# Final residual add for early groups 4, 6 and 7 moved from accumulating GpSimd DMAs to the Vector engine, with x2 reloaded into freed SBUF and stored by the SP queue

A Trainium2 kernel in raw Bass, reviewed for correctness before it was run.

## The reference

~~~python
import numpy as np
import jax
import jax.numpy as jnp
def _softmax(x, axis=-1):
    return jax.nn.softmax(x, axis=axis)
def _gelu(x):
    return jax.nn.gelu(x, approximate=True)
def _silu(x):
    return jax.nn.silu(x)
def _sigmoid(x):
    return jax.nn.sigmoid(x)
def _layernorm(x, axis=-1, eps=1e-05):
    m = jnp.mean(x, axis=axis, keepdims=True)
    v = jnp.var(x, axis=axis, keepdims=True)
    return (x - m) / jnp.sqrt(v + eps)
def _scatter_add(tgt, idx, src, axis=0):
    return tgt.at[idx].add(src)
def _segment_sum(src, seg, n):
    return jax.ops.segment_sum(src, seg, n)
kernel_name = 'mk_sandwich_d1_jaxref_r4_b545b0'
def setup_inputs(seed: int=0):
    np.random.seed(seed)
    _w = jnp.asarray
    def _L0_attn_setup():
        import jax, jax.numpy as jnp
        import numpy as np
        B, S, D = (4, 1024, 512)
        THETA = 10000.0
        LN_EPS = 1e-05
        def _layernorm(x, w, b):
            mu = jnp.mean(x, axis=-1, keepdims=True)
            var = jnp.mean(jnp.square(x - mu), axis=-1, keepdims=True)
            return (x - mu) * jax.lax.rsqrt(var + LN_EPS) * w + b
        def _rope_half(x):
            rot_dim = x.shape[-1] // 2
            seq = x.shape[-2]
            inv_freq = 1.0 / THETA ** (jnp.arange(0, rot_dim, 2, dtype=jnp.float32) / rot_dim)
            freqs = jnp.arange(seq, dtype=jnp.float32)[:, None] * inv_freq[None, :]
            freqs = jnp.repeat(freqs, 2, axis=-1)
            cos, sin = (jnp.cos(freqs), jnp.sin(freqs))
            xl, xr = (x[..., :rot_dim], x[..., rot_dim:])
            x1, x2 = (xl[..., 0::2], xl[..., 1::2])
            rh = jnp.stack((-x2, x1), axis=-1).reshape(xl.shape)
            return jnp.concatenate([xl * cos + rh * sin, xr], axis=-1)
        def _cos_sim(x):
            return x / jnp.linalg.norm(x, axis=-1, keepdims=True)
        key = jax.random.key(seed)
        k0, k1, k2 = jax.random.split(key, 3)
        X = jax.random.normal(k0, (B, S, D), jnp.float32)
        ln_w = jnp.ones((D,), jnp.float32)
        ln_b = jnp.zeros((D,), jnp.float32)
        W_in = jax.random.normal(k1, (D, 3 * D), jnp.float32) * D ** (-0.5)
        b_in = jnp.zeros((3 * D,), jnp.float32)
        W_out = jax.random.normal(k2, (D, D), jnp.float32) * D ** (-0.5)
        b_out = jnp.zeros((D,), jnp.float32)
        return {'X': X, 'ln_w': ln_w, 'ln_b': ln_b, 'W_in': W_in, 'b_in': b_in, 'W_out': W_out, 'b_out': b_out}
    _L0_attn_in = _L0_attn_setup()
    def _L0_ffn_setup():
        import jax, jax.numpy as jnp
        import numpy as np
        K = 2
        def gelu(v):
            return jax.nn.gelu(v, approximate=False)
        key = jax.random.key(seed)
        ks = jax.random.split(key, 10)
        B, S, D, H, E = (4, 512, 512, 256, 8)
        SH = 2 * H
        u = lambda k_, shape, b: jax.random.uniform(k_, shape, jnp.float32, -b, b)
        return {'x': jax.random.normal(ks[0], (B, S, D), jnp.float32), 'gate_w': u(ks[1], (D, E), 1.0 / D), 'w1': u(ks[2], (E, D, H), 1.0 / D), 'b1': u(ks[3], (E, H), 1.0 / np.sqrt(D)), 'w2': u(ks[4], (E, H, D), 1.0 / H), 'b2': u(ks[5], (E, D), 1.0 / np.sqrt(H)), 'shared_w1': u(ks[6], (D, SH), 1.0 / D), 'shared_b1': u(ks[7], (SH,), 1.0 / np.sqrt(D)), 'shared_w2': u(ks[8], (SH, D), 1.0 / SH), 'shared_b2': u(ks[9], (D,), 1.0 / np.sqrt(SH))}
    _L0_ffn_in = _L0_ffn_setup()
    _d = {'L0_attn_X': _L0_attn_in['X'], 'L0_attn_ln_w': _L0_attn_in['ln_w'], 'L0_attn_ln_b': _L0_attn_in['ln_b'], 'L0_attn_W_in': _L0_attn_in['W_in'], 'L0_attn_b_in': _L0_attn_in['b_in'], 'L0_attn_W_out': _L0_attn_in['W_out'], 'L0_attn_b_out': _L0_attn_in['b_out'], 'L0_ffn_gate_w': _L0_ffn_in['gate_w'], 'L0_ffn_w1': _L0_ffn_in['w1'], 'L0_ffn_b1': _L0_ffn_in['b1'], 'L0_ffn_w2': _L0_ffn_in['w2'], 'L0_ffn_b2': _L0_ffn_in['b2'], 'L0_ffn_shared_w1': _L0_ffn_in['shared_w1'], 'L0_ffn_shared_b1': _L0_ffn_in['shared_b1'], 'L0_ffn_shared_w2': _L0_ffn_in['shared_w2'], 'L0_ffn_shared_b2': _L0_ffn_in['shared_b2']}
    _x0 = _d['L0_attn_X']
    _d['L0_attn_X'] = jax.random.normal(jax.random.fold_in(jax.random.key(seed), 1), (2, 2048, 512), dtype=_x0.dtype)
    del _x0
    return _d
def reference(L0_attn_X, L0_attn_ln_w, L0_attn_ln_b, L0_attn_W_in, L0_attn_b_in, L0_attn_W_out, L0_attn_b_out, L0_ffn_gate_w, L0_ffn_w1, L0_ffn_b1, L0_ffn_w2, L0_ffn_b2, L0_ffn_shared_w1, L0_ffn_shared_b1, L0_ffn_shared_w2, L0_ffn_shared_b2):
    def _L0_attn_ref(X, ln_w, ln_b, W_in, b_in, W_out, b_out):
        import jax, jax.numpy as jnp
        import numpy as np
        B, S, D = (4, 1024, 512)
        THETA = 10000.0
        LN_EPS = 1e-05
        def _layernorm(x, w, b):
            mu = jnp.mean(x, axis=-1, keepdims=True)
            var = jnp.mean(jnp.square(x - mu), axis=-1, keepdims=True)
            return (x - mu) * jax.lax.rsqrt(var + LN_EPS) * w + b
        def _rope_half(x):
            rot_dim = x.shape[-1] // 2
            seq = x.shape[-2]
            inv_freq = 1.0 / THETA ** (jnp.arange(0, rot_dim, 2, dtype=jnp.float32) / rot_dim)
            freqs = jnp.arange(seq, dtype=jnp.float32)[:, None] * inv_freq[None, :]
            freqs = jnp.repeat(freqs, 2, axis=-1)
            cos, sin = (jnp.cos(freqs), jnp.sin(freqs))
            xl, xr = (x[..., :rot_dim], x[..., rot_dim:])
            x1, x2 = (xl[..., 0::2], xl[..., 1::2])
            rh = jnp.stack((-x2, x1), axis=-1).reshape(xl.shape)
            return jnp.concatenate([xl * cos + rh * sin, xr], axis=-1)
        def _cos_sim(x):
            return x / jnp.linalg.norm(x, axis=-1, keepdims=True)
        h = _layernorm(X, ln_w, ln_b)
        qkv = h @ W_in + b_in
        Q, K, V = jnp.split(qkv, 3, axis=-1)
        Q = _rope_half(Q)
        K = _rope_half(K)
        A = jnp.sum(_cos_sim(K) * V, axis=-2)
        Y = A[:, None, :] * Q
        Y = Y @ W_out + b_out
        return Y + X
    def _L0_ffn_ref(x, gate_w, w1, b1, w2, b2, shared_w1, shared_b1, shared_w2, shared_b2):
        import jax, jax.numpy as jnp
        import numpy as np
        K = 2
        def gelu(v):
            return jax.nn.gelu(v, approximate=False)
        B, S, D = x.shape
        E = gate_w.shape[1]
        xf = x.reshape(-1, D)
        logits = xf @ gate_w
        top_logits, top_idx = jax.lax.top_k(logits, K)
        top_gates = jax.nn.softmax(top_logits, axis=-1)
        gates = jnp.sum(jax.nn.one_hot(top_idx, E, dtype=xf.dtype) * top_gates[..., None], axis=1)
        h = gelu(jnp.einsum('nd,edh->neh', xf, w1) + b1)
        out_e = jnp.einsum('neh,ehd->ned', h, w2) + b2
        routed = jnp.einsum('ne,ned->nd', gates, out_e)
        shared = gelu(xf @ shared_w1 + shared_b1) @ shared_w2 + shared_b2
        return (routed + shared).reshape(B, S, D)
    x = L0_attn_X
    x = x + _layernorm(_L0_attn_ref(_layernorm(x, axis=-1), L0_attn_ln_w, L0_attn_ln_b, L0_attn_W_in, L0_attn_b_in, L0_attn_W_out, L0_attn_b_out), axis=-1)
    x = x + _layernorm(_L0_ffn_ref(_layernorm(x, axis=-1), L0_ffn_gate_w, L0_ffn_w1, L0_ffn_b1, L0_ffn_w2, L0_ffn_b2, L0_ffn_shared_w1, L0_ffn_shared_b1, L0_ffn_shared_w2, L0_ffn_shared_b2), axis=-1)
    return x
_drawn_inputs = setup_inputs
def setup_inputs(seed=0):
    import zlib
    import numpy as np
    out = dict(_drawn_inputs(seed))
    spreads = {'L0_attn_ln_w': (1.0, 0.2),
     'L0_attn_ln_b': (0.0, 0.1),
     'L0_attn_b_in': (0.0, 0.1),
     'L0_attn_b_out': (0.0, 0.1)}
    factors = {'L0_ffn_w1': 8.0,
     'L0_ffn_b1': 8.0,
     'L0_ffn_w2': 8.0,
     'L0_ffn_shared_w1': 8.0,
     'L0_ffn_shared_b1': 8.0,
     'L0_ffn_shared_w2': 8.0}
    for name, (base, spread) in spreads.items():
        noise = np.random.default_rng([zlib.crc32(name.encode()), seed]).standard_normal(out[name].shape)
        drawn = base * np.exp(spread * noise) if base else spread * noise
        out[name] = jnp.asarray(drawn.astype(out[name].dtype))
    for name, factor in factors.items():
        out[name] = (out[name] * factor).astype(out[name].dtype)
    return out
~~~

## The kernel before

This version passed the check below.

Parts that the change does not touch are left out, as marked.

~~~python
from contextlib import ExitStack
import numpy as np
import concourse.bass as bass
from concourse import mybir
P = 128
F32 = mybir.dt.float32
F32R = mybir.dt.float32r
U32 = mybir.dt.uint32
I32 = mybir.dt.int32
AX = mybir.AxisListType
ALU = mybir.AluOpType
ACT = mybir.ActivationFunctionType
EPS = 1e-5
THETA = 10000.0
KB = 1024
EARLY = (0, 2, 4, 6, 7)
def sandwich_kernel(nc, X, ln_w, ln_b, W_in, b_in, W_out, b_out, gate_w, w1, b1, w2, b2,
                    sw1, sb1, sw2, sb2, b_q, rope_tok, rope_feat, identity, before, bias_parts,
                    out):
    B, S, D = X.shape
    E, _, H = w1.shape
    SH = sw1.shape[1]
    N = B * S
    KD, KH, KS = D // P, H // P, SH // P
    GT = 4
    G = GT * P
    NG = N // G
    GB = NG // B
    NT = N // P
    R = P
    NRT = 2 * NT + E
    PRE = NRT - 2
    NX = 4
    HT = 4
    NRO = 4
    NHOT = 3
    IDW = NRT + 8
    NW = D + 2
    assert D == 4 * P and G == 512 and SH == D and H == 2 * P and E == 8 and NG == 8 and GB == 4
    LATE = tuple(g for g in range(NG) if g not in EARLY)
    def grouped(ap):
        return ap.rearrange("(g t p) d -> g p t d", p=P, t=GT)
    x_groups = grouped(X.rearrange("b s d -> (b s) d"))
    out_groups = grouped(out.rearrange("b s d -> (b s) d"))
    out_tiles = out.rearrange("b s d -> (b s) d").rearrange("(t p) d -> t p d", p=P)
    def dram(name, shape):
        return nc.dram_tensor(name, shape, F32, kind="Internal").ap()
# ... lines 48 to 59 left out
    with ctx:
# ... lines 61 to 72 left out
        def sem(name):
            return ctx.enter_context(nc.semaphore(name))
        bank = [ctx.enter_context(nc.psum_tensor(f"bank{i}", [P, 512], F32)) for i in range(8)]
# ... lines 76 to 118 left out
        UW = KD * H
        UG = 4
        units = [(e, i, 0) for e in range(E) for i in range(2)] + [(E + i, 0, h) for i in range(2) for h in range(2)]
        UB = 3
        w_lo = [at(f"w_lo{i}", kb_, [P, UW], F32R) for i, kb_ in enumerate((128, 132, 194))]
        w_hi = [at(f"w_hi{i}", kb_, [P, UW], F32R) for i, kb_ in enumerate((136, 140, 176))]
        u_uses = [len(range(i, len(units), UB)) for i in range(UB)]
        rc, rsn = at("rc", 144, [P, 2, G]), at("rsn", 148, [P, 2, G])
        rf, rt = at("rf", 152, [P, 2, G]), at("rt", 156, [P, GT, 2, R])
        qh = at("qh", 160, [P, KD, G], F32R)
        kb, vb = [at(f"kb{i}", 168 + 2 * i, [P, D]) for i in range(2)], [at(f"vb{i}", 172 + 2 * i, [P, D]) for i in range(2)]
        sq, prod = [at(f"sq{i}", kb_, [P, D]) for i, kb_ in enumerate((198, 110))], [at(f"prod{i}", 180 + 2 * i, [P, D]) for i in range(2)]
        rot = at("rot", 184, [P, 2, 2, R])
        acc = at("acc", 186, [P, B, D])
        bkv = at("bkv", 190, [P, 2, D])
        raw_o = [at(f"raw_o{i}", kb_, [P, D]) for i, kb_ in enumerate((194, 196, 176, 178))]
        z = [at(f"z{i}", 16 + 8 * i, [P, GT, D]) for i in range(2)]
        n3 = at("n3", 32, [P, GT, D])
        q_lo = [at(f"q_lo{i}", kb_, [P, KD, G], F32R) for i, kb_ in enumerate((48, 40))]
        q_hi = [at(f"q_hi{i}", kb_, [P, KD, G], F32R) for i, kb_ in enumerate((56, 64))]
        B_LO, B_ROWS = 32, 64
        bo_raw, bo_hi = at("bo_raw", 140, [B_ROWS, D]), at("bo_hi", 142, [B_ROWS, D], F32R)
# ... lines 141 to 146 left out
        NHS = 3
# ... lines 148 to 151 left out
        zero_d = at("zero_d", 96, [P, D])
        m1, m2, ms, upto, total, slot, mk = (at(n, 128 + i, [P, E, NT]) for i, n in enumerate(
            ("m1", "m2", "ms", "upto", "total", "slot", "mk")))
        owner_cmp = at("owner_cmp", 130, [P, NRT, E])
        hot_q = [at(f"hot_q{i}", kb_, [P, HT, P], F32R) for i, kb_ in enumerate((135, 137, 128))]
        hot_a = [at(f"hot_a{i}", kb_, [P, HT, NRT], F32R) for i, kb_ in enumerate((139, 139 + HT * NRT * 4 / KB, 132.25))]
        zero_q, zero_a = at("zero_q", 141.25, [P, P], F32R), at("zero_a", 141.75, [P, 2 * IDW], F32R)
        at_f = at("at_f", 142.375, [P, NT, 2])
        tiles, tiles_to, base_e, one_e = (at(n, 142.625 + i / 32, [P, E]) for i, n in enumerate(
            ("tiles", "tiles_to", "base_e", "one_e")))
        a_f, q_f = (at(n, 142.75 + i / 4, [P, 2, NT]) for i, n in enumerate(("a_f", "q_f")))
        slot_i, a_i, q_i = (at(n, 143.25 + i / 4, [P, 2, NT], I32) for i, n in enumerate(("slot_i", "a_i", "q_i")))
        slot_f, owner_f = at("slot_f", 134, [P, 2, NT]), at("owner_f", 129, [P, NRT])
        id_c, id_sum, id_add = at("id_c", 128, [P, 2, NRT]), at("id_sum", 128.5625, [P, NRT]), at("id_add", 129.5, [P, NRT])
        we = at("we", 0, [P, E, 4, KD * H], F32R)
        b2b = at("b2b", 144, [P, E, D])
        xr = [at(f"xr{i}", 160 + 2.03125 * i, [P, NW]) for i in range(NX)]
        b1b = at("b1b", 168.125, [P, E, H])
        x_hi, x_lo = ([at(f"{n}{i}", kb_ + 2 * i, [P, D], F32R) for i in range(2)] for n, kb_ in (("x_hi", 176.125), ("x_lo", 180.125)))
        hg = [at(f"hg{i}", 184.125 + i, [P, H]) for i in range(2)]
        hc = [at(f"hc{i}", 186.125 + i, [P, H]) for i in range(2)]
        g_hi, g_lo = ([at(f"{n}{i}", kb_ + i, [P, H], F32R) for i in range(2)] for n, kb_ in (("g_hi", 188.125), ("g_lo", 190.125)))
        ro = [at(f"ro{i}", 192.125 + 2 * i, [P, D]) for i in range(NRO)]
        f = [at(f"f{g}", 8 * g, [P, GT, D]) for g in range(NG)]
        n3c = [at(f"n3c{i}", kb_, [P, GT, D]) for i, kb_ in enumerate((128, 64, 72))]
        nc_hi, nc_lo = ([at(f"{n}{i}", kb_, [P, KD, G], F32R) for i, kb_ in enumerate(kbs)] for n, kbs in (("nc_hi", (80, 164)), ("nc_lo", (88, 96))))
        c1_hi, c1_lo = at("c1_hi", 136, [P, KD, SH], F32R), at("c1_lo", 104, [P, KD, SH], F32R)
        c2_hi, c2_lo = at("c2_hi", 112, [P, KS, D], F32R), at("c2_lo", 120, [P, KS, D], F32R)
        hsc = [at(f"hsc{i}", 144 + 2 * i, [P, G]) for i in range(2)]
        hc_hi, hc_lo = ([at(f"{n}{i}", kb_ + 24 * i, [P, KS, G], F32R) for i in range(2)] for n, kb_ in (("hc_hi", 148), ("hc_lo", 156)))
        x2c = at("x2c", 136, [P, GT, D])
        c2_raw = at("c2_raw", 8 * LATE[-1], [P, KS, D])
        fst, fmv = at("fst", 192.125, [P, NT, 6]), at("fmv", 193, [P, NT, 2])
        fr, fnm = at("fr", 193.25, [P, NT]), at("fnm", 193.5, [P, NT])
        fv = at("fv", 193.75, [P, NT])
        tp = bank[0:2]
        NB_KV = 4
        kv_ps, q_ps = bank[2:6], bank[6:8]
        gl, sp_, o_ = bank[2], bank[3:5], bank[5:8]
        rank_ps, ids_ps = bank[2], bank[0]
        tc = (bank[1], bank[0], bank[7], bank[2])
        sc = bank[3:7]
        xt_ps, th_ps, h_ps, oe_ps = bank[0:2], (bank[2], bank[7]), bank[3:5], bank[5:7]
        def q_use(g, m):
            return KD * g + m + (1 if g > GB else 0)
        A_USES = (KD * (GB + 1), KD * NG + 1)
        def t2_use(g, k):
            return (KD + 1) * g + k
        fill = {1 + i: (("h", "o")[i % 2], EARLY[i // 2]) for i in range(7)}
        assert all(fill[s][1] == s - 1 for s in (1, 3, 5, 7))
        o_order = []
        for s in range(NG):
            o_order += [("y", s, j) for j in range(GT)]
            if s in fill and fill[s][0] == "o":
                o_order += [("o", fill[s][1], j) for j in range(GT)]
        o_order += [("o", g, j) for g in (6, 7) for j in range(GT)]
        o_use = {what: n for n, what in enumerate(o_order)}
        NO = len(o_order)
        h_order = EARLY
        f_order = [(g, j) for g in h_order for j in range(GT)]
        f_use = {what: n for n, what in enumerate(f_order)}
        NF = len(f_order)
        f_buf = {n: n % 2 for n in range(NF - 2 * GT)}
# ... lines 215 to 217 left out
        def f_sem(u):
            return f_stored[u if u < 2 else 2 if u < 5 else 3]
        def h_use(g, m):
            return KS * h_order.index(g) + m
        assert len(LATE) == 3
        e_tiles = [(g, j) for g in EARLY for j in range(GT)]
        late_order = (("h", 0), ("h", 1), ("o", 0), ("h", 2), ("o", 1), ("o", 2))
        places = [(what, i, m) for what, i in late_order for m in range(GT)]
        def beside(counts):
            upto = [sum(counts[:n]) for n in range(len(counts) + 1)]
            assert upto[-1] == len(e_tiles)
            return {what: e_tiles[upto[n]:upto[n + 1]] for n, what in enumerate(places)}
        measured = beside((0,) * 5 + (1, 3, 2, 1, 1, 1, 1, 3, 3, 2, 2) + (0,) * 8)
        normed_in = beside((0,) * 8 + (1, 1, 1, 2, 1, 1, 1, 1, 2, 2, 2, 2, 2, 1, 0, 0))
        runs = {(what, i, m): [[(LATE[i], m)]] * (what == "o") + [[(g, c) for c in range(GT)] for g, j in measured[what, i, m]
                                                                  if j == GT - 1] for what, i, m in places}
        fv_order = [run for what in places for run in runs[what]]
        fv_use = {run[0]: n for n, run in enumerate(fv_order)}
        fnm_order = [tile for run in fv_order for tile in run]
        fnm_use = {tile: n for n, tile in enumerate(fnm_order)}
        y_of, tile_before = {}, []
        for what, i, m in places:
            y_of[what, i, m] = tile_before + normed_in[what, i, m]
            tile_before = [(LATE[i], m)] if what == "o" else []
        y_order = [tile for what in places for tile in y_of[what]] + tile_before
        y_use = {tile: n for n, tile in enumerate(y_order)}
        front_in, consts_in, late_in = sem("front_in"), sem("consts_in"), sem("late_in")
        consts_set, iotas_set = sem("consts_set"), sem("iotas_set")
        HALF_SET, ONES_SET, PICK_SET, BO_ZERO, GATE_ZERO, F_ZERO, ZEROS_SET = range(1, 8)
        x_in = [sem(f"x_in{i}") for i in range(2)]
        rt_in, rf_in = sem("rt_in"), sem("rf_in")
        raw_in = [sem(f"raw_in{i}") for i in range(KD + 2)]
        w_hi_done, w_split = sem("w_hi_done"), sem("w_split")
        o_raw_in, wo_hi_done, wo_split = sem("o_raw_in"), sem("wo_hi_done"), sem("wo_split")
        b2_summed, b2_stored = sem("b2_summed"), sem("b2_stored")
        raw_w_in, w_stored = [sem(f"raw_w_in{i}") for i in range(UB)], [sem(f"w_stored{i}") for i in range(UB)]
        unit_hi_done, unit_split = sem("unit_hi_done"), sem("unit_split")
        var_ready, rs_ready = sem("var_ready"), sem("rs_ready")
        h_normed = sem("h_normed")
        tp_full, tp_free = sem("tp_full"), sem("tp_free")
        h_hi_done, h_split = sem("h_hi_done"), sem("h_split")
        kv_full, kv_free = sem("kv_full"), sem("kv_free")
        k_rotated = sem("k_rotated")
        ssq_ready, rn_ready = sem("ssq_ready"), sem("rn_ready")
        prod_ready, acc_done = sem("prod_ready"), sem("acc_done")
        q_full, q_free = sem("q_full"), sem("q_free")
        q_sin, q_rotated, q_stored = sem("q_sin"), sem("q_rotated"), [sem(f"q_stored{i}") for i in range(2)]
        q_in = [sem(f"q_in{i}") for i in range(2)]
        q_hi_done, q_split = sem("q_hi_done"), sem("q_split")
        bo_hi_done, bo_split = sem("bo_hi_done"), sem("bo_split")
        o_full, o_free = sem("o_full"), sem("o_free")
# ... lines 269 to 291 left out
        c_in, c_hi_done, c_split = [sem(f"c_in{i}") for i in range(2)], sem("c_hi_done"), sem("c_split")
        n3c_in, f_in = [sem(f"n3c_in{i}") for i in range(len(LATE))], [sem(f"f_in{g}") for g in range(NG)]
        tc_full, tc_free, nc_hi_done = sem("tc_full"), sem("tc_free"), sem("nc_hi_done")
        sc_full, sc_free, hc_hi_done, hc_split = sem("sc_full"), sem("sc_free"), sem("hc_hi_done"), sem("hc_split")
        fc_full, fc_free = sem("fc_full"), sem("fc_free")
        fv_ready, fr_ready, fnm_ready = sem("fv_ready"), sem("fr_ready"), sem("fnm_ready")
        y_normed, y_added, stored, late_stored = sem("y_normed"), sem("y_added"), sem("stored"), sem("late_stored")
        block = ctx.enter_context(nc.Block())
        @block.sync
        def _(sp):
            chunks = [W_in[k * P:(k + 1) * P, (1 + c) * D:(2 + c) * D] for c in range(2) for k in range(KD)]
            chunks += [W_in[k * P:(k + 1) * P, 0:D] for k in range(KD)]
            def load_chunk(n):
                sp.dma_start(stage[n][:, :], chunks[n]).then_inc(raw_in[n if n < KD else KD - 1 + n // KD], 16)
            def load_x(n):
                sp.dma_start(xg[n % 2][:, :, :], x_groups[n % NG]).then_inc(x_in[n % 2], 16)
# ... lines 308 to 333 left out
            def unit_in(u):
                n, i, h = units[u]
                if n < E:
                    w, k = (w1[n], KD) if i == 0 else (w2[n], KH)
                    return w.rearrange("(k p) h -> p k h", p=P), k
                return (sw1, sw2)[n - E].rearrange("(k p) h -> p k h", p=P)[:, 2 * h:2 * h + 2, :], 2
            def unit_out(u, c):
                n, i, h = units[u]
                return we_dram[n, 2 * i + c] if n < E else ws_dram[n - E, c, :, h * UW:(h + 1) * UW]
            def load_unit(u):
                if u >= len(units):
                    return
                if u >= UB:
# ... lines 347 to 361 left out
            for g in range(NG):
                u = UG * (g - 1)
                with_units = 0 <= u < len(units)
                sp.wait_ge(h_normed, g + 1)
                load_x(g + 2)
# ... lines 367 to 394 left out
            def load_s(i, parts):
                for c, w in enumerate(parts):
                    sp.dma_start(w[:, :, :].rearrange("p k h -> p (k h)").bitcast(F32), ws_dram[i, c]).then_inc(s_in[i], 16)
            sp.wait_ge(q_stored[0], 32 * NG // 2)
# ... lines 399 to 411 left out
            for s in range(NG):
# ... lines 413 to 415 left out
                if s == 2:
                    sp.wait_ge(consts_set, F_ZERO)
                    for g in LATE:
                        sp.dma_start(f_groups[g], zero_d[:, :].rearrange("p (o d) -> p o d", o=1).to_broadcast([P, GT, D]))\
                          .then_inc(zero_stored, 16)
                    sp.dma_start(f_dram[N:N + 4 * P, :].rearrange("(t p) d -> p t d", p=P),
                                 zero_d[:, :].rearrange("p (o d) -> p o d", o=1).to_broadcast([P, 4, D])).then_inc(zero_stored, 16)
                if s in (3, 4):
                    e, c = ((4, slice(2, 4)), (6, slice(0, 2)))[s - 3]
                    if e == 6:
                        sp.wait_ge(zero_stored, 16 * (len(LATE) + 1))
                    sp.dma_start(we[:, e, c, :].bitcast(F32), we_dram[e, c].rearrange("c p h -> p c h")).then_inc(we_in, 16)
                late = [fill[s][1]] if s in fill and fill[s][0] == "o" else []
                for g in late:
                    store_f(g, 0)
                    store_f(g, 1)
                sp.wait_ge(x2_ready, GT * (s + 1))
                sp.dma_start(out_groups[s], z[s % 2][:, :, :]).then_inc(x2_stored[s % 2], 16)
                if s == 0:
                    load_s(1, (s2_hi, s2_lo))
# ... lines 436 to 464 left out
            sp.wait_ge(f_stored[3], 16 * f_buf_uses[3])
            load_expert(1)
            sp.wait_ge(s_full, h_use(7, KS - 1) + 1)
            load_expert(7)
            sp.dma_start(b1b[:, :, :].rearrange("p e h -> p (e h)"), b1.rearrange("e h -> (e h)").partition_broadcast(P))\
              .then_inc(bias_in, 16)
            for j in range(GT - 1):
                store_f(7, j)
            sp.wait_ge(o_full, NO)
            sp.wait_ge(b2_stored, 16)
            sp.dma_start(b2b[:, :, :].rearrange("p e d -> p (e d)"), b2_dram.rearrange("e d -> (e d)").partition_broadcast(P))\
              .then_inc(bias_in, 16)
            store_f(7, GT - 1)
            def load_n3(i):
                sp.dma_start(n3c[i][:, :, :], n3_groups[LATE[i]]).then_inc(n3c_in[i], 16)
            def load_f(g):
                sp.dma_start(f[g][:, :, :], f_groups[g]).then_inc(f_in[g], 16)
            sp.wait_ge(dst_ready, 1)
            sp.wait_ge(xt_full, 2 * NX)
            load_n3(0)
            sp.dma_start(c1_hi[:, :, :].rearrange("p k h -> p (k h)").bitcast(F32), ws_dram[0, 0]).then_inc(n3c_in[0], 16)
            for i in range(NRT - 1):
                sp.wait_ge(r_stored[i % NRO], 16 * (i // NRO + 1))
                sp.sem_inc(r_landed, 1)
            load_f(EARLY[0])
            load_f(EARLY[1])
            load_f(LATE[0])
            load_f(EARLY[2])
            load_f(EARLY[3])
            load_f(LATE[1])
            load_f(EARLY[4])
            sp.wait_ge(c_split, KS)
            load_f(LATE[2])
            sp.wait_ge(sc_full, KS * len(LATE))
            sp.dma_start(x2c[:, :, :], out_groups[LATE[2]]).then_inc(f_in[LATE[2]], 16)
            for j in range(GT):
                sp.wait_ge(y_added, j + 1)
                sp.dma_start(out_tiles[GT * LATE[2] + j], f[LATE[2]][:, j, :]).then_inc(late_stored, 16)
            sp.wait_ge(late_stored, 16 * GT)
            sp.wait_ge(stored, 16 * (NT - GT))
        @block.scalar
        def _(act):
            def hi_part(n):
                c, k = (n // KD, n % KD)
                if c == 0:
                    act.wait_ge(raw_in[n], 16)
                elif k == 0:
                    act.wait_ge(raw_in[KD - 1 + c], 16 * KD)
                dst = wkv_hi[:, c, k, :] if c < 2 else wq_hi[:, k, :]
                act.activation(dst, stage[n][:, :], ACT.Copy).then_inc(w_hi_done, 1)
            def front_split(f, u, ks=range(KD)):
                for k in ks:
                    n = KD * f + k
                    act.wait_ge(tp_full, n + 1)
                    if n >= 2:
                        act.wait_ge(h_split, n - 1)
                    act.activation(hb[k % 2][:, :], tp[k % 2][:, :], ACT.Identity, bias=lnb[:, k:k + 1],
                                   scale=lnw[:, k:k + 1]).then_inc(tp_free, 1)
                    if k == 0 and f >= 2:
                        act.wait_ge(q_full, q_use(f - 2, KD - 1) + 1)
                    act.wait_ge(tp_free, 2 + n + 1)
                    act.activation(h_hi[u][:, k, :], hb[k % 2][:, :], ACT.Copy).then_inc(h_hi_done, 1)
            def norm_k(g, j):
                act.wait_ge(k_rotated, GT * g + j + 1)
                act.activation(sq[j % 2][:, :], kb[j % 2][:, :], ACT.Square, accum_out=ssq[j % 2][:, 0:1])\
                   .then_inc(ssq_ready, 1)
            def unit_hi_in(g, i):
                if 0 <= UG * (g - 1) < len(units):
                    unit_hi(UG * (g - 1) + i)
            def bias_q(g, ms=range(KD)):
                for m in ms:
                    n = q_use(g, m)
                    act.wait_ge(q_full, n + 1)
                    if m == 0 and g >= 2:
                        act.wait_ge(q_stored[g % 2], 32 * (g // 2))
                    act.activation(qb[g % 2][:, m, :], q_ps[n % 2][:, :], ACT.Identity, bias=bq[:, m:m + 1])\
# ... lines 541 to 582 left out
            for g in range(NG):
                for j in range(GT):
                    norm_k(g, j)
                    if j == 1 and g >= 1:
                        q_hi_parts(g - 1)
                    if j % 2 == 0:
# ... lines 589 to 621 left out
            def gelu(g, m):
# ... lines 623 to 626 left out
                act.activation(hs[n % NHS][:, :], sp_[n % 2][:, :], ACT.Gelu, bias=sb1c[:, m:m + 1]).then_inc(s_free, 1)
                if m == 0 and n > 0:
                    act.wait_ge(o_full, o_use["o", h_order[n // KS - 1], GT - 1] + 1)
                act.wait_ge(s_free, 2 + n + 1)
# ... lines 631 to 683 left out
            def nc_hi_part(i, k):
                act.wait_ge(tc_full, KD * i + k + 1)
                if i == 2 and k == 0:
                    act.wait_ge(sc_full, KS)
                act.activation(nc_hi[i % 2][:, k, :], tc[k][:, :], ACT.Copy).then_inc(nc_hi_done, 1)
# ... lines 689 to 694 left out
            for i in range(1, PRE + 1):
                u = i % 2
                g_hi_part(i - 1, 1 - u)
                if i < PRE:
                    x_hi_part(i + 1, 1 - u)
                    gate_row(i + 1)
                else:
                    nc_hi_part(0, 0)
                scale_row_before(i)
# ... lines 704 to 708 left out
            def gelu_c(i, m):
                n = KS * i + m
                act.wait_ge(sc_full, n + 1)
                if n >= 2:
                    act.wait_ge(hc_split, n - 1)
                act.activation(hsc[m % 2][:, :], sc[m if i == 0 else m % 2][:, :], ACT.Gelu, bias=sb1c[:, m:m + 1]).then_inc(sc_free, 1)
                if m == 0 and i > 1:
                    act.wait_ge(fc_full, GT * (i - 1))
                act.wait_ge(sc_free, n + 1)
# ... lines 718 to 727 left out
            act.wait_ge(oe_full, NRT - 1)
            act.dma_start(n3c[1][:, :, :], n3_groups[LATE[1]]).then_inc(n3c_in[1], 16)
            act.dma_start(c1_lo[:, :, :].rearrange("p k h -> p (k h)").bitcast(F32), ws_dram[0, 1]).then_inc(c_in[0], 16)
            scale_row(PRE)
            act.dma_start(c2_raw[:, :, :], sw2.rearrange("(k p) d -> p k d", p=P)).then_inc(c_in[1], 16)
            act.dma_start(n3c[2][:, :, :], n3_groups[LATE[2]]).then_inc(n3c_in[2], 16)
            for k in range(KD):
                nc_hi_part(1, k)
            for what, i, m in places:
                if what == "h":
                    gelu_c(i, m)
                if (what, i) == ("h", 1):
                    c2_hi_part(m)
                if (what, i, m) == ("h", 1, 1):
                    for k in range(KD):
                        nc_hi_part(2, k)
                for g, j in y_of[what, i, m]:
                    normed(g, j)
            normed(*y_order[-1])
        @block.vector
        def _(dve):
# ... lines 749 to 757 left out
            def lo_part(n):
                c, k = (n // KD, n % KD)
                hi, lo = (wkv_hi[:, c, k, :], wkv_lo[:, c, k, :]) if c < 2 else (wq_hi[:, k, :], wq_lo[:, k, :])
                dve.wait_ge(w_hi_done, n + 1)
                dve.tensor_tensor(lo, stage[n][:, :], hi.bitcast(F32), ALU.subtract).then_inc(w_split, 1)
# ... lines 763 to 891 left out
            def z_tile(g, j):
                n = o_use["y", g, j]
                if j == 0 and g >= 2:
                    dve.wait_ge(x2_stored[g % 2], 16 * (g // 2))
                    dve.wait_ge(n3_ready, GT * (g - 1))
# ... lines 897 to 1134 left out
            for i in range(1, PRE + 1):
# ... lines 1136 to 1138 left out
                if i < PRE:
                    x_lo_part(i + 1, 1 - u)
                else:
                    nc_lo_part(0, 0)
                h_out(i, u, e)
# ... lines 1144 to 1156 left out
            def variances(run):
                (g, j), n = run[0], len(run)
                t = GT * g + j
                for i in range(n):
                    last = dve.bn_aggr(fmv[:, t + i, :], fst[:, t + i, :])
                done(last)
                dve.tensor_scalar(fv[:, t:t + n], fmv[:, t:t + n, 1], EPS, None, ALU.add).then_inc(fv_ready, 1)
            def shifts(run):
                (g, j), n = run[0], len(run)
                t = GT * g + j
                dve.wait_ge(fr_ready, fv_use[g, j] + 1)
                done(dve.scalar_tensor_tensor(fnm[:, t:t + n], fmv[:, t:t + n, 0], -1.0, fr[:, t:t + n], ALU.mult, ALU.mult))
                dve.tensor_tensor(fnm[:, t:t + n], fnm[:, t:t + n], znm[:, g, j:j + n], ALU.add).then_inc(fnm_ready, n)
            def early_tile(g, j):
                if j == 0:
                    dve.wait_ge(f_in[g], 16)
                last = dve.bn_stats(fst[:, GT * g + j, :], f[g][:, j, :])
                if j == GT - 1:
                    done(last)
                    variances([(g, c) for c in range(GT)])
            def late_tile(i, j):
                g, n = LATE[i], GT * i + j
                if j == 0:
                    dve.wait_ge(f_in[g], 32 if i == len(LATE) - 1 else 16)
                dve.wait_ge(fc_full, n + 1)
                dve.tensor_tensor(f[g][:, j, :], bank[5 + n % 2][:, :], f[g][:, j, :], ALU.add).then_inc(fc_free, 1)
                dve.wait_ge(fc_free, 2 + n + 1)
                done(dve.bn_stats(fst[:, GT * g + j, :], f[g][:, j, :]))
                variances([(g, j)])
            def add_x2(j):
                g = LATE[-1]
                dve.wait_ge(y_normed, y_use[g, j] + 1)
                dve.tensor_tensor(f[g][:, j, :], f[g][:, j, :], x2c[:, j, :], ALU.add).then_inc(y_added, 1)
            def c2_lo_part(k):
                dve.wait_ge(c_hi_done, k + 1)
                dve.tensor_tensor(c2_lo[:, k, :], c2_raw[:, k, :], c2_hi[:, k, :].bitcast(F32), ALU.subtract).then_inc(c_split, 1)
            nc_lo_parts(1)
            waiting = []
            for what, i, m in places:
                if what == "h":
                    hc_lo_part(i, m)
                    if i == 1:
                        c2_lo_part(m)
                else:
                    late_tile(i, m)
                for run in waiting:
                    shifts(run)
                if what == "o" and i == len(LATE) - 1 and m >= 2:
                    add_x2(m - 2)
                waiting = runs[what, i, m]
                if (what, i, m) == ("h", 1, 1):
                    nc_lo_parts(2)
                for g, j in measured[what, i, m]:
                    early_tile(g, j)
            add_x2(GT - 2)
            for run in waiting:
                shifts(run)
            add_x2(GT - 1)
        @block.gpsimd
        def _(pool):
            small = dict(allow_small_or_imprecise_dtypes=True)
            def front_rs(f):
                pool.wait_ge(var_ready, f + 1)
                pool.tensor_tensor(rs[:, f, :, :], vp[:, :, :], half[:, 0:2 * GT].rearrange("p (c t) -> p c t", c=2),
                                   ALU.pow).then_inc(rs_ready, 1)
            def front_lo(f):
                u = f % 2
                for k in range(KD):
                    pool.wait_ge(h_hi_done, KD * f + k + 1)
                    pool.tensor_tensor(h_lo[u][:, k, :], hb[k % 2][:, :], h_hi[u][:, k, :].bitcast(F32), ALU.subtract)\
                        .then_inc(h_split, 1)
            def rnorm(g, j):
                pool.wait_ge(ssq_ready, GT * g + j + 1)
                pool.tensor_tensor(rn[j % 2][:, :], ssq[j % 2][:, :], half[:, 0:1], ALU.pow).then_inc(rn_ready, 1)
            def accumulate(g, j):
                t = GT * g + j
                pool.wait_ge(prod_ready, 2 + t + 1)
                pool.wait_ge(acc_done, B + t)
                a = acc[:, g // GB, :]
                pool.tensor_tensor(a, a, prod[j % 2][:, :], ALU.add).then_inc(acc_done, 1)
            def q_times_sin(g):
                pool.wait_ge(rf_in, 16 * (g + 1))
# ... lines 1239 to 1285 left out
            pool.wait_ge(gates_stored, 16)
            pool.wait_ge(zero_stored, 16 * (len(LATE) + 1))
            for u in range(4):
                pool.wait_ge(f_stored[u], 16 * f_buf_uses[u])
# ... lines 1290 to 1297 left out
                pool.wait_ge(r_landed, before_it)
                pool.sem_inc(may_gather, 1)
                pool.indirect_dma_start(f_dram, bass.IndirectOffsetOnAxis(dst[:, i:i + 1], 0), ro[i % NRO][:, :], None,
                                        compute_op=ALU.add).then_inc(r_stored[i % NRO], 16)
            for i in range(NX):
                gather(i, i)
            pool.wait_ge(dst_ready, 1)
            for i in range(NRT - 1):
                if i + NX < NRT - 1:
                    pool.wait_ge(xt_full, i + 1)
                    pool.wait_ge(gate_ready, i + 1)
                    gather(i + NX, i % NX)
                if i >= 3:
                    scatter(i - 3)
            for i in range(NRT - 4, NRT - 1):
                scatter(i)
            pool.wait_ge(x2_stored[0], 16 * NG // 2)
            pool.wait_ge(x2_stored[1], 16 * NG // 2)
            def roots(run):
                (g, j), n = run[0], len(run)
                t = GT * g + j
                pool.wait_ge(fv_ready, fv_use[g, j] + 1)
                pool.tensor_tensor(fr[:, t:t + n], fv[:, t:t + n], half[:, 0:n], ALU.pow).then_inc(fr_ready, 1)
            def add_to_out(g, j):
                if g == LATE[-1]:
                    return
                pool.wait_ge(y_normed, y_use[g, j] + 1)
                pool.sem_inc(may_gather, 1)
                pool.dma_start(out_tiles[GT * g + j], f[g][:, j, :], accum_op=ALU.add).then_inc(stored, 16)
            normed_before = []
            for what in places:
                for run in runs[what]:
                    roots(run)
                for g, j in normed_before:
                    add_to_out(g, j)
                normed_before = y_of[what]
            for g, j in normed_before:
                add_to_out(g, j)
        @block.tensor
        def _(pe):
            def transposes(dst, src, k):
                for j in range(GT):
                    last = pe.transpose(dst[:, j * P:(j + 1) * P], src[:, j, k * P:(k + 1) * P], ident[:, :])
                return last
            def product(dst, hi, lo, w_hi, w_lo, more=False):
                for k in range(KD):
                    pe.matmul(dst, hi(k), w_hi(k), start=(k == 0), stop=False)
                    pe.matmul(dst, hi(k), w_lo(k), start=False, stop=False)
                    last = pe.matmul(dst, lo(k), w_hi(k), start=False, stop=(k == KD - 1 and not more))
                return last
            def turn(f, ks=range(KD)):
# ... lines 1349 to 1377 left out
            for g in range(NG):
                pe.wait_ge(h_split, KD * (g + 1))
                for j in range(GT):
                    if g == 0 and j == 0:
                        pe.wait_ge(w_split, KD)
                    kv(g, j, 0)
                    if g == 0 and j == 0:
                        pe.wait_ge(w_split, 2 * KD)
                    if j == GT - 1 and g + 1 < NG:
                        turn(g + 1, (0, 1))
                    kv(g, j, 1)
                if g == 0:
                    pe.wait_ge(w_split, 3 * KD)
                for m in range(KD):
                    q(g, m)
                    if m == 0 and g + 1 < NG:
                        turn(g + 1, (2, 3))
                if g == GB:
                    sum_acc(0)
            sum_acc(1)
            def attend(s, j):
# ... lines 1399 to 1410 left out
                product(o_[n % 3][:, :], lambda k: q_hi[u][:, k, c], lambda k: q_lo[u][:, k, c],
                        lambda k: wo_hi[b][:, k, :], lambda k: wo_lo[b][:, k, :], more=True)
                if s == 0 and j == 0:
                    pe.wait_ge(bo_split, 2)
                pe.matmul(o_[n % 3][:, :], ones_f[0:B_ROWS, :], bo[:, :], start=False, stop=True).then_inc(o_full, 1)
# ... lines 1416 to 1453 left out
            def shared_o(g, j):
                n = o_use["o", g, j]
                if g == h_order[0] and j == 0:
                    pe.wait_ge(s_in[1], 32)
                pe.wait_ge(hs_split, h_use(g, KS - 1) + 1)
# ... lines 1459 to 1546 left out
            def late_turn_part(i, k):
                pe.wait_ge(tc_free, KD * i + k + 1)
                transposes(tc[k], n3c[i], k).then_inc(tc_full, 1)
            pe.wait_ge(owner_ready, 1)
            pe.wait_ge(o_free, 3 + NO)
# ... lines 1552 to 1556 left out
            for i in range(1, PRE + 1):
# ... lines 1558 to 1560 left out
                if i < PRE:
                    x_turn(i + 1, 1 - u, (i + 1) % NX)
                else:
                    pe.wait_ge(n3c_in[0], 32)
                    pe.wait_ge(xt_free, PRE)
# ... lines 1566 to 1579 left out
            def late_h_part(i, m, lo):
                c, u = slice(m * P, (m + 1) * P), i % 2
                dst = sc[m if i == 0 else m % 2][:, :]
                if lo:
                    for k in range(KD):
# ... lines 1585 to 1590 left out
            def late_h(i):
# ... lines 1592 to 1602 left out
                for m in range(KS):
                    pe.wait_ge(sc_free, KS * i + m - 1)
                    late_h_part(i, m, False)
                    late_h_part(i, m, True)
                    if i == 1 and m == 1:
                        late_turn(2)
            def late_o(i):
# ... lines 1610 to 1624 left out
_NAMES = ["X", "ln_w", "ln_b", "W_in", "b_in", "W_out", "b_out"]
_FFN = ["gate_w", "w1", "b1", "w2", "b2", "shared_w1", "shared_b1", "shared_w2", "shared_b2"]
# ... lines 1627 to 1635 left out
def kernel(**inputs):
# ... lines 1637 to 1656 left out
    E = a["L0_ffn_b2"].shape[0]
# ... lines 1658 to 1661 left out
    for name, x in host.items():
        x = np.ascontiguousarray(x)
        arrays[f"in_{name}"] = x
        args.append(nc.dram_tensor(f"in_{name}", x.shape, mybir.dt.from_np(x.dtype), kind="ExternalInput").ap())
    out = nc.dram_tensor("out_0", (Bn, S, D), F32, kind="ExternalOutput").ap()
# ... lines 1667 to 1670 left out
~~~

## The change

In the tail, the last three early groups (`ADDED = EARLY[2:]`) no longer finish through an accumulating DMA into `out`. Their x2 rows are read back into the `n3c` buffers once the late transposes have used them. The Vector engine adds them to the normalised tiles one place after ScalarE makes them, and SP stores the sums with plain DMAs. Group 5 already worked this way, so the change widens that path and takes twelve tiles off the GpSimd queue.

~~~diff
--- before.py
+++ after.py
@@ -178,9 +178,10 @@
         c1_hi, c1_lo = at("c1_hi", 136, [P, KD, SH], F32R), at("c1_lo", 104, [P, KD, SH], F32R)
         c2_hi, c2_lo = at("c2_hi", 112, [P, KS, D], F32R), at("c2_lo", 120, [P, KS, D], F32R)
         hsc = [at(f"hsc{i}", 144 + 2 * i, [P, G]) for i in range(2)]
         hc_hi, hc_lo = ([at(f"{n}{i}", kb_ + 24 * i, [P, KS, G], F32R) for i in range(2)] for n, kb_ in (("hc_hi", 148), ("hc_lo", 156)))
-        x2c = at("x2c", 136, [P, GT, D])
+        ADDED = EARLY[2:]
+        x2c = {g: at(f"x2c{g}", kb_, [P, GT, D]) for g, kb_ in zip(ADDED + LATE[-1:], (128, 64, 72, 136))}
         c2_raw = at("c2_raw", 8 * LATE[-1], [P, KS, D])
         fst, fmv = at("fst", 192.125, [P, NT, 6]), at("fmv", 193, [P, NT, 2])
         fr, fnm = at("fr", 193.25, [P, NT]), at("fnm", 193.5, [P, NT])
         fv = at("fv", 193.75, [P, NT])
@@ -240,8 +241,11 @@
             y_of[what, i, m] = tile_before + normed_in[what, i, m]
             tile_before = [(LATE[i], m)] if what == "o" else []
         y_order = [tile for what in places for tile in y_of[what]] + tile_before
         y_use = {tile: n for n, tile in enumerate(y_order)}
+        add_in = {what: [tile for tile in (y_of[places[n - 1]] if n else []) if tile[0] in ADDED] for n, what in enumerate(places)}
+        add_order = [tile for what in places for tile in add_in[what]] + [(LATE[-1], j) for j in range(GT)]
+        add_use = {tile: n for n, tile in enumerate(add_order)}
         front_in, consts_in, late_in = sem("front_in"), sem("consts_in"), sem("late_in")
         consts_set, iotas_set = sem("consts_set"), sem("iotas_set")
         HALF_SET, ONES_SET, PICK_SET, BO_ZERO, GATE_ZERO, F_ZERO, ZEROS_SET = range(1, 8)
         x_in = [sem(f"x_in{i}") for i in range(2)]
@@ -485,8 +489,10 @@
             sp.dma_start(c1_hi[:, :, :].rearrange("p k h -> p (k h)").bitcast(F32), ws_dram[0, 0]).then_inc(n3c_in[0], 16)
             for i in range(NRT - 1):
                 sp.wait_ge(r_stored[i % NRO], 16 * (i // NRO + 1))
                 sp.sem_inc(r_landed, 1)
+            def load_x2(g):
+                sp.dma_start(x2c[g][:, :, :], out_groups[g]).then_inc(f_in[g], 16)
             load_f(EARLY[0])
             load_f(EARLY[1])
             load_f(LATE[0])
             load_f(EARLY[2])
@@ -494,15 +500,18 @@
             load_f(LATE[1])
             load_f(EARLY[4])
             sp.wait_ge(c_split, KS)
             load_f(LATE[2])
+            sp.wait_ge(tc_full, KD * len(LATE))
+            for g in ADDED:
+                load_x2(g)
             sp.wait_ge(sc_full, KS * len(LATE))
-            sp.dma_start(x2c[:, :, :], out_groups[LATE[2]]).then_inc(f_in[LATE[2]], 16)
-            for j in range(GT):
-                sp.wait_ge(y_added, j + 1)
-                sp.dma_start(out_tiles[GT * LATE[2] + j], f[LATE[2]][:, j, :]).then_inc(late_stored, 16)
-            sp.wait_ge(late_stored, 16 * GT)
-            sp.wait_ge(stored, 16 * (NT - GT))
+            load_x2(LATE[2])
+            for n, (g, j) in enumerate(add_order):
+                sp.wait_ge(y_added, n + 1)
+                sp.dma_start(out_tiles[GT * g + j], f[g][:, j, :]).then_inc(late_stored, 16)
+            sp.wait_ge(late_stored, 16 * len(add_order))
+            sp.wait_ge(stored, 16 * (NT - len(add_order)))
         @block.scalar
         def _(act):
             def hi_part(n):
                 c, k = (n // KD, n % KD)
@@ -1182,12 +1191,13 @@
                 dve.tensor_tensor(f[g][:, j, :], bank[5 + n % 2][:, :], f[g][:, j, :], ALU.add).then_inc(fc_free, 1)
                 dve.wait_ge(fc_free, 2 + n + 1)
                 done(dve.bn_stats(fst[:, GT * g + j, :], f[g][:, j, :]))
                 variances([(g, j)])
-            def add_x2(j):
-                g = LATE[-1]
+            def add_x2(g, j):
+                if j == 0 and g in ADDED:
+                    dve.wait_ge(f_in[g], 32)
                 dve.wait_ge(y_normed, y_use[g, j] + 1)
-                dve.tensor_tensor(f[g][:, j, :], f[g][:, j, :], x2c[:, j, :], ALU.add).then_inc(y_added, 1)
+                dve.tensor_tensor(f[g][:, j, :], f[g][:, j, :], x2c[g][:, j, :], ALU.add).then_inc(y_added, 1)
             def c2_lo_part(k):
                 dve.wait_ge(c_hi_done, k + 1)
                 dve.tensor_tensor(c2_lo[:, k, :], c2_raw[:, k, :], c2_hi[:, k, :].bitcast(F32), ALU.subtract).then_inc(c_split, 1)
             nc_lo_parts(1)
@@ -1200,19 +1210,21 @@
                 else:
                     late_tile(i, m)
                 for run in waiting:
                     shifts(run)
+                for tile in add_in[what, i, m]:
+                    add_x2(*tile)
                 if what == "o" and i == len(LATE) - 1 and m >= 2:
-                    add_x2(m - 2)
+                    add_x2(LATE[-1], m - 2)
                 waiting = runs[what, i, m]
                 if (what, i, m) == ("h", 1, 1):
                     nc_lo_parts(2)
                 for g, j in measured[what, i, m]:
                     early_tile(g, j)
-            add_x2(GT - 2)
+            add_x2(LATE[-1], GT - 2)
             for run in waiting:
                 shifts(run)
-            add_x2(GT - 1)
+            add_x2(LATE[-1], GT - 1)
         @block.gpsimd
         def _(pool):
             small = dict(allow_small_or_imprecise_dtypes=True)
             def front_rs(f):
@@ -1318,9 +1330,9 @@
                 t = GT * g + j
                 pool.wait_ge(fv_ready, fv_use[g, j] + 1)
                 pool.tensor_tensor(fr[:, t:t + n], fv[:, t:t + n], half[:, 0:n], ALU.pow).then_inc(fr_ready, 1)
             def add_to_out(g, j):
-                if g == LATE[-1]:
+                if (g, j) in add_use:
                     return
                 pool.wait_ge(y_normed, y_use[g, j] + 1)
                 pool.sem_inc(may_gather, 1)
                 pool.dma_start(out_tiles[GT * g + j], f[g][:, j, :], accum_op=ALU.add).then_inc(stored, 16)
~~~

## The check

The check is the build for the chip, then a run in the instruction-level simulator with its race detector on. The run must end, and the outputs must be finite and agree with the reference within bounds. The ways it can end:

A. it passes
B. a data race: two accesses to the same memory (SBUF, PSUM or DRAM) that nothing orders, a PSUM bank conflict among them
C. a semaphore race: a wait that different increments can meet, or an increment or clear that is not ordered with a wait and can change what the wait sees
D. deadlock or hang: instructions wait on each other for ever, whether the build finds the cycle, the simulator stops, or the run times out
E. NaN or inf turns up in an output or on the way
F. wrong values: finite, but they differ from the reference by more than the check allows
G. a read of memory that was never written or still holds another tile's data, or an access out of bounds
H. the build refuses the kernel: no space, an operand or instruction that the hardware rules do not allow, or a check of the builder such as low-precision accumulation
I. the chip stops the program with an error

## The review, before the run

The constants are EARLY = (0,2,4,6,7), LATE = (1,3,5) and ADDED = (4,6,7). The places 0–23 are h0, h1, o0, h2, o1, o2, four each.

**Buffers: safe.** `x2c[4]`, `x2c[6]` and `x2c[7]` sit at 128, 64 and 72, which are exactly `n3c[0..2]`. Their last readers are the PE transposes that raise `tc_full`. `sp.wait_ge(tc_full, KD * len(LATE))` waits for all twelve. `f[7]` ends at 64 and `nc_hi[0]` starts at 80, so nothing else is live there. `x2c[5]` keeps its place over `c1_hi`, behind `sc_full` at 12.

**x2 in DRAM: safe.** Groups 6 and 7 were stored from `z[0]` and `z[1]` at 16–32. That is expert 1's weight region. SP's earlier `load_expert(1)` overwrites it behind SP's waits on `x2_stored[0]` and `x2_stored[1]`, so SP is already ordered after those stores. No accumulating DMA now touches groups 4 to 7, because `add_to_out` returns when `(g, j) in add_use`.

**Order and counts of adds: safe.** `normed_in` puts (4,0) in place 15 and (7,3) in place 21, so `add_in` covers places 16 to 22. No ADDED tile falls in the last place and is lost. At place 22 the Vector engine adds (7,3) and then (5,0), which matches `add_order`. There are 16 adds, 16 `late_stored` DMAs, and 16 left for `stored`.

**Deadlock: none found.** At place n the Vector engine waits for ScalarE's tiles of place n-1. The newest shift those need is done at place n-1; (3,0), for example, is shifted at place 17 and needed by the adds of place 18. SP reaches `load_x2` after `c_split` and `tc_full`, both met by about place 7. The new `f_in[g] >= 32` wait at place 16 or later can therefore be met.

**`f_in[g]` for g in ADDED: least trusted.** The semaphore now receives 16 from `load_f(g)` and 16 from `load_x2(g)`. Two waits use it: `early_tile` with `dve.wait_ge(f_in[g], 16)`, and `add_x2` with 32. The second needs both loads and is sound. The first is meant to prove that `f[g]` has landed. It does so only if `load_x2(g)` cannot add anything until either that wait has passed or `load_f(g)` has landed.

- `measured` puts early tile 8, (4,0), at place 10, tile 12, (6,0), at place 12, and tile 16, (7,0), at place 14.
- SP issues `load_x2` after `c_split` at 4, raised by `c2_lo_part(3)` at place 7, and after `tc_full` at 12. The last transposes follow `if i == 1 and m == 1: late_turn(2)`, about place 5.
- Neither wait follows the Vector engine's `f_in[g] >= 16` wait. SP never waits for `load_f(g)` to land either.

So both DMAs can be in flight when `early_tile` waits for 16. The increments of `load_x2(g)`, or a mix of both loads' engine completions, can satisfy it. Sharing the SP queue is no help. The Trainium skill's "DMA: Bandwidth & Descriptors" says that completion is not FIFO per issuing engine, and that two in-flight DMAs on one semaphore can pass an intermediate threshold early. `bn_stats` could then read `f[g]` before its load has landed. By those places the count may already be 32.

Group 5 avoided this because its only wait, in `late_tile`, asks for 32. The rest of the kernel gives separate semaphores to concurrently pending loads, or waits for their total. A separate semaphore for the x2 loads, or an SP wait for `f_in[g] >= 16` before `load_x2(g)`, would close it.

**Numerics.** The sum is the same fp32 y + x2, so values are very likely right in the simulator's timing.

Chances: A 14%, B 8%, C 72%, D 2%, E 0.5%, F 1%, G 1.5%, H 0.5%, I 0.5%.

Forecast: C

## The result

The version failed with a semaphore race.

~~~text
SemaphoreRace: DVE (I-6542) waits for semaphore $236 f_in4 >= 16, which can be met by SP (I-771) (incremented it to 16) and also by SP (I-778) (incremented it to 32): on hardware the wait may pass after either.
~~~

## The repair

A later version passed the same check. Against the failing version:

~~~diff
--- before.py
+++ after.py
@@ -485,19 +485,19 @@
                 sp.dma_start(f[g][:, :, :], f_groups[g]).then_inc(f_in[g], 16)
             sp.wait_ge(dst_ready, 1)
             sp.wait_ge(xt_full, 2 * NX)
             load_n3(0)
             sp.dma_start(c1_hi[:, :, :].rearrange("p k h -> p (k h)").bitcast(F32), ws_dram[0, 0]).then_inc(n3c_in[0], 16)
             for i in range(NRT - 1):
                 sp.wait_ge(r_stored[i % NRO], 16 * (i // NRO + 1))
                 sp.sem_inc(r_landed, 1)
             def load_x2(g):
-                sp.dma_start(x2c[g][:, :, :], out_groups[g]).then_inc(f_in[g], 16)
+                sp.dma_start(x2c[g][:, :, :], out_groups[g]).then_inc(n3c_in[ADDED.index(g)] if g in ADDED else f_in[g], 16)
             load_f(EARLY[0])
             load_f(EARLY[1])
             load_f(LATE[0])
             load_f(EARLY[2])
             load_f(EARLY[3])
             load_f(LATE[1])
             load_f(EARLY[4])
             sp.wait_ge(c_split, KS)
             load_f(LATE[2])
@@ -1188,19 +1188,19 @@
                 if j == 0:
                     dve.wait_ge(f_in[g], 32 if i == len(LATE) - 1 else 16)
                 dve.wait_ge(fc_full, n + 1)
                 dve.tensor_tensor(f[g][:, j, :], bank[5 + n % 2][:, :], f[g][:, j, :], ALU.add).then_inc(fc_free, 1)
                 dve.wait_ge(fc_free, 2 + n + 1)
                 done(dve.bn_stats(fst[:, GT * g + j, :], f[g][:, j, :]))
                 variances([(g, j)])
             def add_x2(g, j):
                 if j == 0 and g in ADDED:
-                    dve.wait_ge(f_in[g], 32)
+                    dve.wait_ge(n3c_in[ADDED.index(g)], 48 if g == ADDED[0] else 32)
                 dve.wait_ge(y_normed, y_use[g, j] + 1)
                 dve.tensor_tensor(f[g][:, j, :], f[g][:, j, :], x2c[g][:, j, :], ALU.add).then_inc(y_added, 1)
             def c2_lo_part(k):
                 dve.wait_ge(c_hi_done, k + 1)
                 dve.tensor_tensor(c2_lo[:, k, :], c2_raw[:, k, :], c2_hi[:, k, :].bitcast(F32), ALU.subtract).then_inc(c_split, 1)
             nc_lo_parts(1)
             waiting = []
             for what, i, m in places:
                 if what == "h":
~~~

## Which parts matter

Each of these was run through the same check:

- only the part of the repair at lines 494 to 494 (from `sp.dma_start(x2c[g][:, :, :], out_groups[g]).then_inc(f_in[g], 16)`) of the failing version: deadlocked ("DeadlockException: Deadlock detected! / simulate(): machine quiescent with 43 timeline(s) still parked — deadlock: /   core 0 I-19862: parked on DeviceAcquire { device: Engine { engine: PE, component: WAIT_STAGE }, role: OTHER, parts: DeviceParts { mask: 65535, mode: 0 } }")
- only the part of the repair at lines 1197 to 1197 (from `dve.wait_ge(f_in[g], 32)`) of the failing version: failed with a semaphore race, as before

## Why

**Fault.** `load_x2` raises the same semaphore as `load_f`: `sp.dma_start(x2c[g][:, :, :], out_groups[g]).then_inc(f_in[g], 16)`. For g = 4, 6 and 7, `f_in[g]` therefore receives 16 twice. The Vector engine has two waits on it. `early_tile` asks for `dve.wait_ge(f_in[g], 16)`, meant as "f[g] has landed". `add_x2` asks for 32.

**Which instructions.** Counting one instruction per line in SP's tail, with I-771 as `load_f(EARLY[2])`, which is `load_f(4)`:

- 772 to 774 are the loads of f[6], f[3] and f[7].
- 775 is the wait on `c_split`, and 776 is the load of f[5].
- 777 is the wait on `tc_full`.
- 778 is `load_x2(4)`.

This agrees with the message: I-771 takes `f_in4` to 16 and I-778 takes it to 32. The refused waiter asks for 16, so it is the wait in `early_tile(4, 0)`.

**Why nothing orders them.** By `measured`, (4,0) is the ninth early tile and is taken at place 10.

- SP needs `c_split` at 4. `c2_lo_part(3)` raises that at place 7.
- SP also needs `tc_full` at 12. Its last transposes come from `late_turn(2)`, issued in `late_h(1)` at m == 1, place 5.

Neither lies after the Vector engine's wait at place 10, and no shown SP line before `load_x2(4)` waits for `load_f(4)` to land. `load_x2(4)` can be in flight, or finished, when the Vector engine tests for 16. Reaching 16 then does not identify the load.

**Repair.** Line 494 moves the x2 loads of ADDED to `n3c_in[ADDED.index(g)]`. After that, `f_in[4]`, `f_in[6]` and `f_in[7]` each have one increment, and 16 means that f[g] has landed. This removes the race; it does not merely silence the check.

Line 1197 moves the consumer to the new semaphore with the right totals:

- `n3c_in[0]` gets 16 from `load_n3(0)`, 16 from `c1_hi` and 16 from `load_x2(4)`, which makes 48.
- `n3c_in[1]` and `n3c_in[2]` get 16 + 16, which makes 32.

Reuse is safe as far as the shown lines go. The late transposes consume the n3c loads before `tc_full` reaches 12, and SP issues `load_x2` only after that. PE's `n3c_in[0]` wait for 32 stands before those transposes. Other waits on `n3c_in` may be in left-out lines, but the repaired version passed.

**The part runs.** Line 1197 alone still fails with a semaphore race, since `f_in[4]` still has two increments. So line 494 carries the cure.

Line 494 alone deadlocks. In Vector-engine order, `early_tile(4, 0)` passes at place 10. `add_x2(4, 0)` comes at place 16 and waits for `f_in[4]` at 32. SP's only increment of it, `load_f(4)`, stands earlier in SP's order and gives 16; no later one exists. The Vector engine stops there, and SP, waiting for `y_added`, stops behind it. The printed line names only a parked PE instruction, so the whole chain to it is not shown. Line 1197 is thus the necessary counterpart of line 494.

**Not settled.** The message names only `f_in4`. Groups 6 and 7 have the same shape but no message of their own. Whether an SP wait on `f_in[g]` before `load_x2(g)` would also satisfy the checker was not run.

## On a chip

It could do harm: the Trainium skill's "DMA: Bandwidth & Descriptors" says that two in-flight DMAs sharing a semaphore can satisfy a wait with a mix of their engines' increments, so `bn_stats` could read rows of f[4] that have not landed. By the code, `load_f(4)` is issued four loads and two waits before `load_x2(4)`, so it would take a large skew between DMA engines. Nothing shown says how often that happens.

## The review in hindsight

The review named the cause and the right letter. The deciding step was to list every wait on `f_in[g]` and ask which increments could satisfy each one. The wait for 32 is sound, but the wait for 16 in `early_tile` is not, because between `load_f(g)` and `load_x2(g)` SP's shown waits are those on `c_split` and `tc_full`. Working out the places (10, 12 and 14 for the early tiles, against about 7 for SP's gates) showed that nothing put the wait first. The contrast with group 5, whose only wait asks for 32, also holds.

One statement goes further than the evidence. The review says that either a separate semaphore "or an SP wait for `f_in[g] >= 16` before `load_x2(g)`, would close it". The runs support a separate semaphore. The SP wait would ensure that f[g] has landed before a second increment, but the Vector engine's wait for 16 could still come after both increments, and whether the checker accepts that was not run.

## What to carry to other kernels

When a change adds a second DMA increment to an existing semaphore, list every older wait on it, not just the new wait for the larger total. For each wait for the smaller count, check whether it is ordered before the second DMA is issued; if it is not, and nothing that the second DMA is ordered after waits for the first to land, that DMA's increments may meet it. The repair here gave the new load a semaphore whose earlier wait, as far as shown, lies before it. Move the increment and its wait together, with the totals recounted: here one half alone deadlocked and the other half alone left the race.
